# A change to a kernel

A Trainium2 kernel in Tile for eight cores. Each change is traced through the code before it is run; then its result is given, and at the end why.

## The inputs

From the reference program:

~~~python
kernel_name = 'mk_adj_preln_d2_adj_r2_941539'
~~~

The reference program's inputs, by name, type and shape, before any split over the cores:

~~~text
x: bfloat16 [5120, 64]
adj: bfloat16 [5120, 5120]
L0_gnn_W_u: bfloat16 [64, 64]
L0_gnn_diag_u: bfloat16 [2048]
L0_gnn_par_u: bfloat16 [2]
L0_gnn_W_i: bfloat16 [64, 64]
L0_gnn_diag_i: bfloat16 [3072]
L0_gnn_par_i: bfloat16 [2]
L0_gnn_ln_gamma: bfloat16 [64]
L0_gnn_ln_beta: bfloat16 [64]
L1_gnn_W1: bfloat16 [64, 64]
L1_gnn_wih1: bfloat16 [192, 64]
L1_gnn_whh1: bfloat16 [192, 64]
L1_gnn_bih1: bfloat16 [192]
L1_gnn_bhh1: bfloat16 [192]
L1_gnn_W2: bfloat16 [64, 64]
L1_gnn_wih2: bfloat16 [192, 64]
L1_gnn_whh2: bfloat16 [192, 64]
L1_gnn_bih2: bfloat16 [192]
L1_gnn_bhh2: bfloat16 [192]
~~~

## The kernel

This version passes the check below.

~~~python
import concourse.bass as bass
from concourse import mybir
from concourse.masks import make_identity
BF = mybir.dt.bfloat16
F32 = mybir.dt.float32
ACT = mybir.ActivationFunctionType
ALU = mybir.AluOpType
ENG = mybir.EngineType
G8 = [list(range(8))]
EPS = 1e-5
IN_FLIGHT = 3
BLKS = ((0, 1), (2, 3, 4))
NB = (2, 3)
CH = ((0, 1), (2, 3), (4,))
NC = (2, 2, 1)
CO = (0, 128, 256)
CW = (128, 128, 64)
def mov(c, hf):
    m0 = 256 * c + CW[c] * hf
    return slice(m0, m0 + CW[c])
def pieces(c):
    return ((0, 0, 128, 0), (1, 0, 128, 1)) if c < 2 else ((0, 0, 64, 0), (0, 64, 64, 1))
def input_shard_spec():
    c = ("core_a", "core_b", "hbm")
    return {"x": (c, None), "adj": (c, None)}
def bcast_rows(ap, n=128):
    return bass.AP(tensor=ap.tensor, offset=ap.offset, ap=[[0, n]] + list(ap.ap))
def flat(ap):
    return ap.rearrange("p b f -> p (b f)")
def kernel(tc, ins, outs):
    nc = tc.nc
    with tc.sbuf_pool(name="big", bufs=1) as big, tc.sbuf_pool(name="wk", bufs=1) as wk, tc.psum_pool(
        name="ps", bufs=1
    ) as psum:
        buf = {
            nm: [big.tile([128, 8, 64 * NB[c]], BF, name=f"{nm}{c}") for c in range(2)]
            for nm in ("rv", "tall")
        }
        buf["h2all"] = [big.tile([128, 8, 64], BF, name=f"h2all{b}") for b in range(5)]
        buf["h1all"] = [big.tile([128, 8, 64 * NC[c]], BF, name=f"h1all{c}") for c in range(3)]
        buf["oall"] = [big.tile([64, 8, 128 * NC[c]], BF, name=f"oall{c}") for c in range(3)]
        with tc.manual_schedule(
            engines={ENG.PE, ENG.DVE, ENG.Activation, ENG.Pool, ENG.SP}
        ), tc.collective(
            replica_groups=G8, shared_outs=[t[:] for ts in buf.values() for t in ts], sems=15
        ) as cc:
            body(tc, nc, ins, outs[0], big, wk, psum, buf, cc)
def body(tc, nc, ins, out, big, wk, psum, buf, cc):
    x, adj = ins["x"], ins["adj"]
    sem = iter(cc.sems)
    def bank(tag, shape, dt=F32, name="pt"):
        return psum.tile(shape, dt, name=name, tag=tag)
    def exchange(dst, src, **kw):
        k = next(sem)
        n = cc.remote_dma_broadcast_einops(dst[:], src, remote_sem=k, **kw)
        cc.wait_inc(k, n, acquire=[dst[:]])
    def mm(o, a, b, start, stop=True):
        nc.tensor.matmul(o, lhsT=a, rhs=b, start=start, stop=stop, skip_group_check=True)
    AG = dict(repeat="R p f -> S p R f")
    def after_ins(i, earlier):
        tc.add_manual_dep(
            i.ins,
            earlier.ins.name,
            mybir.DependencyInfo(mybir.DependencyClass.Sync, mybir.DependencyReason.DATA),
            reason="order of the transfers",
        )
    def small(dst, src):
        nc.sync.dma_start(out=dst, in_=src)
    zz = wk.tile([128, 512], BF, name="zz")
    nc.vector.memset(zz[:], 0.0)
    epsc = wk.tile([128, 1], F32, name="epsc")
    nc.vector.memset(epsc[:], EPS)
    warm = wk.tile([128, 1], F32, name="warm")
    nc.scalar.activation(warm[:], epsc[:], ACT.Sqrt)
    xo = wk.tile([128, 5, 64], BF, name="xo")
    small(xo[:], x[:, :].rearrange("(b p) f -> p b f", p=128))
    dg = wk.tile([40, 128], BF, name="dg")
    W0 = wk.tile([128, 64], BF, name="W0")
    par = wk.tile([128, 4], BF, name="par")
    gb = wk.tile([128, 2, 64], BF, name="gb")
    brow = wk.tile([12, 2, 64], BF, name="brow")
    wl = [
        (wk.tile([64, 64], BF, name=f"W{l}"), wk.tile([64, 6, 2, 64], BF, name=f"wcat{l}")) for l in range(2)
    ]
    def dup(ap, outer):
        return bass.AP(tensor=ap.tensor, offset=ap.offset, ap=outer + [[0, 2], [1, 64]])
    def gru_small(l):
        jobs = [lambda: small(wl[l][0][:], ins[f"L1_gnn_W{l + 1}"][:, :])]
        for i, nm in enumerate(("wih", "whh")):
            for h in range(2):
                jobs.append(
                    lambda i=i, nm=nm, h=h: small(
                        wl[l][1][:, 3 * i : 3 * i + 3, h, :],
                        ins[f"L1_gnn_{nm}{l + 1}"][:, :].rearrange("(g o) d -> o g d", g=3),
                    )
                )
        for i, nm in enumerate(("bih", "bhh")):
            r = 6 * l + 3 * i
            jobs.append(
                lambda r=r, nm=nm: small(
                    brow[r : r + 3, :, :], dup(ins[f"L1_gnn_{nm}{l + 1}"][:], [[64, 3]])
                )
            )
        return jobs
    after = {
        0: [
            lambda: small(dg[0:16, :], ins["L0_gnn_diag_u"][:].rearrange("(g p) -> g p", p=128)),
            lambda: small(dg[16:40, :], ins["L0_gnn_diag_i"][:].rearrange("(g p) -> g p", p=128)),
            lambda: small(par[:, 0:2], bcast_rows(ins["L0_gnn_par_u"][:])),
            lambda: small(par[:, 2:4], bcast_rows(ins["L0_gnn_par_i"][:])),
        ],
        1: [
            lambda: small(W0[0:64, :], ins["L0_gnn_W_u"][:, :]),
            lambda: small(W0[64:128, :], ins["L0_gnn_W_i"][:, :]),
        ],
        4: [
            lambda: small(gb[:, 0, :], bcast_rows(ins["L0_gnn_ln_gamma"][:])),
            lambda: small(gb[:, 1, :], bcast_rows(ins["L0_gnn_ln_beta"][:])),
        ],
    }
    after[15] = gru_small(0) + gru_small(1)
    L = [[None] * 8 for _ in range(2)]
    adj_dmas = []
    for c in (1, 0):
        w, c0 = 128 * NB[c], 128 * BLKS[c][0]
        for S in range(8):
            t = big.tile([128, 5, w], BF, name=f"L{c}{S}")
            d = nc.sync.dma_start(
                out=t[:], in_=adj[:, 640 * S + c0 : 640 * S + c0 + w].rearrange("(b p) j -> p b j", p=128)
            )
            if len(adj_dmas) >= IN_FLIGHT:
                after_ins(d, adj_dmas[-IN_FLIGHT])
            for j in after.get(len(adj_dmas), ()):
                j()
            adj_dmas.append(d)
            L[c][S] = t
    ident = wk.tile([128, 128], BF, name="ident")
    make_identity(nc, ident[:])
    bd = [[wk.tile([128, 3, 128], BF, name=f"bd{l}{i}") for i in range(2)] for l in range(2)]
    for l in range(2):
        for i in range(2):
            nc.gpsimd.memset(bd[l][i][:], 0.0)
    D = wk.tile([128, 40], F32, name="D")
    mk = wk.tile([128, 40], F32, name="mk")
    for hf in range(2):
        sl = slice(64 * hf, 64 * hf + 64)
        nc.vector.memset(mk[sl, 0:16], 1.0 - hf)
        nc.vector.memset(mk[sl, 16:40], 1.0 * hf)
    pid = nc.vector.partition_id()
    def spin(o, n, start=True):
        for _ in range(n):
            nc.tensor.matmul(o, lhsT=zz[:, 0:128], rhs=zz[:, 0 : o.shape[-1]], start=start, stop=True, skip_group_check=True)
    dum0 = bank("p0", [128, 512], name="dum")
    spin(dum0[:], 8)
    def ln_stats(src, nm, n):
        st = wk.tile([128, n, 6], F32, name=f"st{nm}")
        mv = wk.tile([128, n, 2], F32, name=f"mv{nm}")
        rstd = wk.tile([128, n], F32, name=f"rstd{nm}")
        for b in range(n):
            nc.vector.bn_stats(out=st[:, b, :], in_=src[:, b, :])
        for b in range(n):
            nc.vector.bn_aggr(out=mv[:, b, :], in_=st[:, b, :])
        nc.scalar.activation(rstd[:], mv[:, :, 1], ACT.Sqrt, bias=epsc[:])
        return mv, rstd, wk.tile([128, n, 64], F32, name=f"xc{nm}")
    def ln_relu(src, nm, n, out, between=None):
        mv, rstd, u = ln_stats(src, nm, n)
        nc.vector.tensor_tensor(u[:], src[:], mv[:, :, 0:1].to_broadcast([128, n, 64]), ALU.subtract)
        if between:
            between()
        nc.vector.reciprocal(rstd[:], rstd[:])
        nc.vector.scalar_tensor_tensor(
            out, u[:], 0.0, rstd[:].unsqueeze(2).to_broadcast([128, n, 64]), ALU.max, ALU.mult
        )
        return rstd
    P = [big.tile([128, 8, 64 * NB[c]], BF, name=f"P{c}") for c in range(2)]
    AT = [[None] * 5 for _ in range(8)]
    cnt = [0, 0]
    def transposes(c, S, act, only=None):
        for i, b in enumerate(BLKS[c]):
            if only is not None and i not in only:
                continue
            at = big.tile([128, 640], BF, name=f"AT{S}_{b}")
            j = cnt[0]
            if j < 6:
                tag = ("T0", "T1", "T2", "p0", "t1", "hB")[j]
            else:
                tag = ("T0", "T1", "T2", "p0")[(j - 6) % 4] if j < 36 else ("T2", "t0", "T0", "T1")[j - 36]
            pT = bank(tag, [128, 640], BF, name="pT")
            cnt[0] += 1
            for k in range(5):
                nc.tensor.transpose(
                    pT[:, 128 * k : 128 * k + 128], in_=L[c][S][:, k, 128 * i : 128 * i + 128], identity=ident[:]
                )
            (nc.vector.tensor_copy, nc.scalar.copy)[act[i]](at[:], pT[:])
            AT[S][b] = at
    def pass1(c, Ss):
        n = NB[c]
        tp = bank(f"t{cnt[1] % 2}", [128, len(Ss), n, 64], name="tp")
        cnt[1] += 1
        for s, S in enumerate(Ss):
            for k in range(5):
                for i in range(n):
                    mm(
                        tp[:, s, i, :],
                        L[c][S][:, k, 128 * i : 128 * i + 128],
                        e[:, k, :],
                        start=(s == 0 and i == 0 and k == 0),
                        stop=(k == 4),
                    )
        nc.vector.tensor_copy(P[c][:, Ss[0] : Ss[0] + len(Ss), :], tp[:].rearrange("p s b f -> p s (b f)"))
    def a2a(c):
        exchange(buf["rv"][c], P[c][:], rearrange="R p S f -> S p R f")
    def t_gather(c, tm):
        exchange(buf["tall"][c], tm[:], **AG)
    def tsum(c):
        ts = bank("p0", [128, 64 * NB[c]], name="tsum")
        for R in range(8):
            mm(ts[:], ident[:], buf["rv"][c][:, R, :], start=(R == 0), stop=(R == 7))
        tm = wk.tile([128, 64 * NB[c]], BF, name=f"tm{c}")
        nc.vector.tensor_copy(tm[:], ts[:])
        t_gather(c, tm)
    def tsum_pool(c):
        w, rv = 64 * NB[c], buf["rv"][c]
        a = wk.tile([128, 4, w], F32, name="tsa")
        tm = wk.tile([128, w], BF, name=f"tm{c}")
        nc.gpsimd.tensor_tensor(a[:], rv[:, 0:4, :], rv[:, 4:8, :], ALU.add)
        nc.gpsimd.tensor_tensor(a[:, 0:2, :], a[:, 0:2, :], a[:, 2:4, :], ALU.add)
        d = nc.gpsimd.tensor_tensor(tm[:], a[:, 0, :], a[:, 1, :], ALU.add)
        after_ins(d, adj_dmas[-2])
        t_gather(c, tm)
    dgp = bank("t0", [128, 40], BF, name="dgp")
    nc.tensor.transpose(dgp[:], in_=dg[:], identity=ident[0:40, 0:40])
    pp = wk.tile([128, 2], F32, name="pp")
    sd = wk.tile([128, 5], F32, name="sd")
    mo = wk.tile([128, 5], F32, name="mo")
    hd = wk.tile([128, 5, 2, 64], BF, name="hd")
    h = hd[:, :, 0, :]
    ln_relu(xo, "x", 5, h, lambda: nc.vector.tensor_copy(mo[:], mk[:, bass.ds(pid * 5, 5)]))
    nc.vector.tensor_copy(hd[:, :, 1, :], h)
    parv = par[:].rearrange("p (a b) -> p a b", b=2)
    nc.vector.tensor_tensor(pp[:], parv[:, :, 0], parv[:, :, 1], ALU.mult)
    nc.vector.tensor_scalar(D[:, 0:16], dgp[:, 0:16], pp[:, 0:1], None, ALU.mult)
    nc.vector.tensor_scalar(D[:, 16:40], dgp[:, 16:40], pp[:, 1:2], None, ALU.mult)
    nc.vector.tensor_copy(sd[:], D[:, bass.ds(pid * 5, 5)])
    transposes(1, 0, (1, 1, 1), (0, 1))
    hT0 = wk.tile([128, 5, 128], BF, name="hT0")
    hTp0 = bank("hB", [128, 5, 128], BF, name="hTp0")
    for b in range(5):
        nc.tensor.transpose(hTp0[:, b, :], in_=hd[:, b].rearrange("p v f -> p (v f)"), identity=ident[:])
    for b1, b2 in ((0, 3), (3, 5)):
        nc.vector.tensor_tensor(
            hT0[:, b1:b2, :], hTp0[:, b1:b2, :], mo[:, b1:b2].unsqueeze(2).to_broadcast([128, b2 - b1, 128]), ALU.mult
        )
    transposes(1, 0, (1, 1, 1), (2,))
    ep = bank("hA", [128, 5, 64], name="ep")
    e = wk.tile([128, 5, 64], BF, name="e")
    transposes(1, 1, (1, 1, 0), (0, 1))
    for b in range(5):
        mm(ep[:, b, :], hT0[:, b, :], W0[:], start=(b == 0))
    for b in range(5):
        nc.vector.scalar_tensor_tensor(e[:, b, :], ep[:, b, :], sd[:, b : b + 1], h[:, b, :], ALU.mult, ALU.add)
    transposes(1, 1, (1, 1, 0), (2,))
    base = wk.tile([128, 5, 64], F32, name="base")
    wT = {}
    def prep_T():
        wT["p"] = bank("p0", [128, 14, 64], BF, name="wTp")
        wT["b"] = bank("hA", [128, 10], name="wTb")
        for l in range(2):
            W, wcat = wl[l]
            for g in range(6):
                nc.tensor.transpose(
                    wT["p"][:, 7 * l + g, :],
                    in_=wcat[:, g].rearrange("p a b -> p (a b)"),
                    identity=ident[0:64, 0:64],
                )
            nc.tensor.transpose(wT["p"][0:64, 7 * l + 6, :], in_=W[:], identity=ident[0:64, 0:64])
        mm(wT["b"][:], brow[:].rearrange("p a b -> p (a b)"), cmb[:].rearrange("p l k -> p (l k)"), start=True)
    def prep1(l):
        o, wTp = 7 * l, wT["p"]
        WT = wk.tile([64, 2, 64], BF, name=f"WT{l}")
        nc.scalar.copy(WT[:], wTp[0:64, o + 6 : o + 7, :].to_broadcast([64, 2, 64]))
        wiT = wk.tile([64, 192], BF, name=f"wiT{l}")
        nc.scalar.copy(wiT[:], wTp[0:64, o : o + 3, :].rearrange("p g o -> p (g o)"))
        return WT, wiT
    def prep_h(l, copy):
        for hf in range(2):
            sl = slice(64 * hf, 64 * hf + 64)
            copy(bd[l][1][sl, :, sl], wT["p"][sl, 7 * l + 3 : 7 * l + 6, :])
    def prep2(l, WT, wiT, copy):
        Wcp = bank(("t1", "t0")[l], [128, 3, 64], name="Wcp")
        mm(Wcp[:].rearrange("p g o -> p (g o)"), WT[:].rearrange("p a b -> p (a b)"), wiT[:], start=True)
        def evac():
            for hf in range(2):
                sl = slice(64 * hf, 64 * hf + 64)
                copy(bd[l][0][sl, :, sl], Wcp[sl, :, :])
        return evac
    cmb = wk.tile([12, 2, 5], BF, name="cmb")
    idv = ident[0:12, 0:12].rearrange("p (l i g) -> p l i g", l=2, i=2)
    nc.gpsimd.tensor_tensor(cmb[:, :, 0], idv[:, :, 0, 0], idv[:, :, 1, 0], ALU.add)
    nc.gpsimd.tensor_tensor(cmb[:, :, 2], idv[:, :, 0, 1], idv[:, :, 1, 1], ALU.add)
    nc.gpsimd.tensor_scalar(cmb[:, :, 1], cmb[:, :, 2], -1.0, None, ALU.mult)
    nc.gpsimd.tensor_copy(cmb[:, :, 3], idv[:, :, 0, 2])
    nc.gpsimd.tensor_copy(cmb[:, :, 4], idv[:, :, 1, 2])
    bst = wk.tile([128, 2, 5], F32, name="bst")
    bsl = [bst[:, l, :] for l in range(2)]
    transposes(1, 2, (1, 0, 1))
    pass1(1, (0,))
    pass1(1, (1,))
    transposes(1, 3, (0, 1, 0))
    pass1(1, (2,))
    pass1(1, (3,))
    transposes(1, 4, (1, 0, 1))
    pass1(1, (4,))
    transposes(1, 5, (0, 1, 0))
    pass1(1, (5,))
    pass1(1, (6,))
    transposes(1, 6, (1, 0, 1))
    pass1(1, (7,))
    nc.gpsimd.tensor_tensor(base[:], xo[:], h, ALU.add)
    nc.gpsimd.tensor_tensor(base[:], base[:], gb[:, 1:2, :].to_broadcast([128, 5, 64]), ALU.add)
    a2a(1)
    pass1(0, (0,))
    transposes(1, 7, (0, 1, 0))
    pass1(0, (1,))
    tsum_pool(1)
    for S in range(5):
        transposes(0, S, (1, 0))
        pass1(0, (S + 2,))
    transposes(0, 5, (1, 0))
    pass1(0, (7,))
    a2a(0)
    for S in (6, 7):
        transposes(0, S, (1, 0))
    tall = buf["tall"]
    hh = {}
    for b, tag in ((0, "hA"), (1, "T2"), (2, "t0"), (3, "t1"), (4, "hB")):
        hh[b] = bank(tag, [128, 64], name="hh")[:]
    def pass2(cin, blks, Ss=range(8)):
        for k in blks:
            for S in Ss:
                for i, b in enumerate(BLKS[cin]):
                    mm(
                        hh[k],
                        AT[S][b][:, 128 * k : 128 * k + 128],
                        tall[cin][:, S, 64 * i : 64 * i + 64],
                        start=(cin == 1 and S == 0 and i == 0),
                        stop=(cin == 0 and S == 7 and b == BLKS[cin][-1]),
                    )
    pass2(1, (0,))
    tsum(0)
    pass2(1, (1, 2))
    pass2(1, (3,), range(3))
    pass2(0, (0, 1, 2))
    pass2(1, (3,), range(3, 8))
    pass2(0, (3,))
    pass2(1, (4,))
    pass2(0, (4,))
    hTs = [wk.tile([128, 320], BF, name=f"hT{l}") for l in range(2)]
    x1 = [wk.tile([128, NC[c], 64], F32, name=f"x1{c}") for c in range(3)]
    h2 = [wk.tile([128, 64], BF, name=f"h2{b}") for b in range(5)]
    x1d = [nc.dram_tensor(f"x1d{c}", [128 * NC[c], 64], F32)[:, :] for c in range(3)]
    x1p = [wk.tile([64, 2 * NC[c], 64], F32, name=f"x1p{c}") for c in range(3)]
    x1s = [None] * 3
    def x1_store(c, after):
        x1s[c] = nc.sync.dma_start(out=x1d[c].rearrange("(b p) f -> p b f", p=128), in_=x1[c][:])
        after_ins(x1s[c], after)
    def x1_load(c, after):
        ld = nc.sync.dma_start(out=x1p[c][:], in_=x1d[c].rearrange("(p b) f -> p b f", p=64))
        after_ins(ld, x1s[c])
        after_ins(ld, after)
    class Norm:
        def __init__(self, b):
            self.b = b
            self.x1 = x1[b // 2][:, b % 2, :]
            self.st = wk.tile([128, 2, 6], F32, name=f"st{b}")
            self.mv = wk.tile([128, 2, 2], F32, name=f"mv{b}")
            self.rs = wk.tile([128, 2], F32, name=f"rs{b}")
            self.u = [wk.tile([128, 64], F32, name=f"u{b}{j}") for j in range(2)]
        def S(self, j):
            nc.vector.bn_stats(out=self.st[:, j, :], in_=(hh[self.b], self.x1)[j])
        def A(self, j):
            nc.vector.bn_aggr(out=self.mv[:, j, :], in_=self.st[:, j, :])
        def Q(self, j):
            nc.scalar.activation(self.rs[:, j : j + 1], self.mv[:, j, 1:2], ACT.Sqrt, bias=epsc[:])
        def R(self, j):
            nc.vector.reciprocal(self.rs[:, j : j + 1], self.rs[:, j : j + 1])
        def C(self):
            nc.vector.scalar_tensor_tensor(
                self.u[0][:], hh[self.b], self.mv[:, 0, 0:1], gb[:, 0, :], ALU.subtract, ALU.mult
            )
        def X(self):
            nc.vector.scalar_tensor_tensor(
                self.x1, self.u[0][:], self.rs[:, 0:1], base[:, self.b, :], ALU.mult, ALU.add
            )
        def U(self):
            nc.vector.tensor_scalar(self.u[1][:], self.x1, self.mv[:, 1, 0:1], 0.0, ALU.subtract, ALU.max)
        def H(self, act):
            o, u, rs = h2[self.b][:], self.u[1][:], self.rs[:, 1:2]
            if act:
                self.last = nc.scalar.activation(o, u, ACT.Copy, scale=rs)
            else:
                self.last = nc.vector.tensor_scalar(o, u, rs, None, ALU.mult)
            exchange(buf["h2all"][self.b], o, **AG)
    class Layer:
        def __init__(self, l):
            self.l = l
            self.sp = [bank(("T0", "T1", "T2")[c], [128, CW[c]], name=f"sp{c}") for c in range(3)]
            self.T, self.rz, self.nn, self.nat = {}, {}, {}, {}
            self.cnt = [0, 0, 0]
            for c in range(3):
                for nm, dt in (("sT", BF), ("r", BF), ("q", F32), ("z", BF), ("omz", BF), ("n", BF), ("zh", BF), ("no", BF)):
                    self.T[nm, c] = wk.tile([128, CW[c]], dt, name=f"{nm}{l}{c}")
        def inn(self, blk, co, S0=0, S1=8):
            for S in range(S0, S1):
                if self.l == 0:
                    w = buf["h2all"][blk][:, S, :]
                else:
                    w = buf["h1all"][blk // 2][:, S, 64 * (blk % 2) : 64 * (blk % 2) + 64]
                k = self.cnt[co]
                self.cnt[co] += 1
                for hf in range(2):
                    mm(
                        self.sp[co][64 * hf : 64 * hf + 64, :],
                        w,
                        AT[S][blk][:, mov(co, hf)],
                        start=(k == 0),
                        stop=(k == 39),
                    )
        def gates(self, c):
            self.rz[c] = bank(("hA", "hB", "t0")[c], [128, 2, CW[c]], name=f"rz{c}")
        def gh(self, c):
            self.gates(c)
            cs = slice(CO[c], CO[c] + CW[c])
            for g in range(2):
                mm(self.rz[c][:, g, :], bd[self.l][1][:, g, :], hTs[self.l][:, cs], start=(g == 0), stop=False)
        def copy(self, c, copy):
            copy(self.T["sT", c][:], self.sp[c][:])
        def gi(self, c):
            sT, cs = self.T["sT", c], slice(CO[c], CO[c] + CW[c])
            self.gh(c)
            for g in range(2):
                mm(self.rz[c][:, g, :], bd[self.l][0][:, g, :], sT[:], start=False)
            nn = bank(("T0", "T1", "hA")[c], [128, 2, CW[c]], name=f"nn{c}")
            mm(nn[:, 0, :], bd[self.l][1][:, 2, :], hTs[self.l][:, cs], start=True)
            mm(nn[:, 1, :], bd[self.l][0][:, 2, :], sT[:], start=False)
            self.nn[c] = nn
        def r(self, c):
            nc.scalar.activation(self.T["r", c][:], self.rz[c][:, 0, :], ACT.Sigmoid, bias=bsl[self.l][:, 0:1])
        def z(self, c):
            nc.scalar.activation(self.T["z", c][:], self.rz[c][:, 1, :], ACT.Sigmoid, bias=bsl[self.l][:, 2:3])
        def omz(self, c):
            nc.scalar.activation(
                self.T["omz", c][:], self.rz[c][:, 1, :], ACT.Sigmoid, bias=bsl[self.l][:, 1:2], scale=-1.0
            )
        def q(self, c):
            t = self.T["q", c]
            nc.vector.scalar_tensor_tensor(
                t[:], self.nn[c][:, 0, :], bsl[self.l][:, 4:5], self.T["r", c][:], ALU.add, ALU.mult
            )
            nc.vector.tensor_tensor(t[:], t[:], self.nn[c][:, 1, :], ALU.add)
        def tanh(self, c):
            nc.scalar.activation(self.T["n", c][:], self.T["q", c][:], ACT.Tanh, bias=bsl[self.l][:, 3:4])
        def zh(self, c):
            nc.vector.tensor_tensor(
                self.T["zh", c][:], self.T["z", c][:], hTs[self.l][:, CO[c] : CO[c] + CW[c]], ALU.mult
            )
        def no(self, c):
            nc.vector.tensor_tensor(self.T["no", c][:], self.T["n", c][:], self.T["omz", c][:], ALU.mult)
        def nat_bank(self, c, tag):
            shape = [128, NC[c], 64] if self.l == 0 else [64, 2 * NC[c], 64]
            self.nat[c] = bank(tag, shape, name="nat")
        def to_rows(self, c, k):
            src = self.T[("zh", "no")[k], c]
            if self.l == 0:
                ps = [(b, p0, pw, hf, slice(0, pw)) for b, p0, pw, hf in pieces(c)]
            else:
                n = 2 * NC[c]
                ps = [(b, 32 * hf, 32, hf, slice(b, b + 31 * n + 1, n)) for b in range(n) for hf in range(2)]
            for pi, (b, p0, pw, hf, cs) in enumerate(ps):
                mm(
                    self.nat[c][p0 : p0 + pw, b, :],
                    src[:, cs],
                    ident[:, 64 * hf : 64 * hf + 64],
                    start=(k == 0 and (pi == 0 or (pi == 1 and pw < 128))),
                    stop=(k == 1),
                )
        def out(self, c):
            nat = self.nat[c]
            if self.l == 0:
                h1 = wk.tile([128, NC[c], 64], BF, name=f"h1{c}")
                nc.vector.tensor_relu(h1[:], nat[:])
                exchange(buf["h1all"][c], flat(h1[:]), **AG)
                return
            n, r0 = 2 * NC[c], 128 * CH[c][0]
            o = wk.tile([64, n, 64], BF, name=f"o{c}")
            nc.vector.scalar_tensor_tensor(o[:], nat[:], 0.0, x1p[c][:], ALU.max, ALU.add)
            oall = buf["oall"][c]
            exchange(oall, flat(o[:]), **AG)
            ov = out[:, :].rearrange("(s r) f -> s r f", s=8)[:, r0 : r0 + 64 * n, :]
            (nc.scalar if c == 2 else nc.sync).dma_start(out=ov.rearrange("s (p b) f -> p s (b f)", b=n), in_=oall[:])
        def chains(self, tags, fill):
            self.copy(0, nc.vector.tensor_copy)
            fill[0]()
            self.gi(0)
            self.r(0), self.z(0), self.omz(0)
            self.q(0), self.tanh(0), self.zh(0)
            fill[1]()
            self.copy(1, nc.scalar.copy)
            fill[2]()
            self.no(0)
            self.nat_bank(0, tags[0])
            self.to_rows(0, 0)
            self.to_rows(0, 1)
            self.gi(1)
            self.r(1), self.z(1), self.omz(1)
            if self.l == 0:
                self.out(0)
                self.q(1)
            else:
                self.q(1)
                self.out(0)
            fill[3]()
            self.copy(2, nc.scalar.copy)
            fill[4]()
            self.gi(2)
            self.tanh(1), self.zh(1), self.no(1)
            self.r(2), self.z(2), self.omz(2)
            self.q(2)
            self.nat_bank(1, tags[1])
            self.to_rows(1, 0)
            fill[5]()
            self.to_rows(1, 1)
            self.out(1)
            self.tanh(2), self.zh(2)
            self.no(2)
            self.nat_bank(2, tags[0])
            fill[6]()
            self.to_rows(2, 0)
            self.to_rows(2, 1)
            self.out(2)
    def own_rows(c):
        hTp = bank(("hA", "hB", "t0")[c], [128, CW[c]], name="hTp")
        for b, p0, w, hf in pieces(c):
            mm(hTp[64 * hf : 64 * hf + 64, :], h2[CH[c][b]][:], ident[:, p0 : p0 + w], start=True)
        return nc.vector.tensor_copy(hTs[0][:, CO[c] : CO[c] + CW[c]], hTp[:])
    N = [Norm(b) for b in range(5)]
    for tok in (
        "S00 A00 Q00 S01 C00 R00 A01 Q01 X0 C01 S10 R01 S02 A10 Q10 X1 U0 S11 R10 H0 A02 A11 Q11 Q02 S03 U1 C02 A03 Q03 "
        "T R11 H1 C03 R02 S04 X2 R03 A04 Q04 S12 X3 A12 Q12 C04 U2 S13 R12 W H2 R04 A13 Q13 V X4 U3 S14 R13 H3 A14 Q14 U4 R14 H4"
    ).split():
        if tok == "T":
            prep_T()
        elif tok == "W":
            w0 = prep1(0)
        elif tok == "V":
            w1 = prep1(1)
        elif tok[0] in "SAQR":
            getattr(N[int(tok[2])], tok[0])(int(tok[1]))
        elif tok[0] == "H":
            N[int(tok[1])].H(tok != "H4")
        else:
            getattr(N[int(tok[-1])], tok[0])()
    for c in range(3):
        x1_store(c, N[4].last)
    nc.scalar.copy(bst[:].rearrange("p l k -> p (l k)"), wT["b"][:])
    nc.scalar.activation(warm[:], N[4].rs[:, 1:2], ACT.Sigmoid)
    y = Layer(0)
    for co in range(3):
        y.inn(0, co)
    prep_h(0, nc.vector.tensor_copy)
    for co in range(2):
        y.inn(1, co)
    y.inn(2, 0)
    ev0 = prep2(0, *w0, nc.vector.tensor_copy)
    ev1 = prep2(1, *w1, nc.scalar.copy)
    y.inn(3, 0)
    x1_load(0, own_rows(0))
    ev0()
    y.inn(4, 0)
    prep_h(1, nc.scalar.copy)
    ev1()
    y2 = []
    def next_layer(S0, S1):
        if not y2:
            y2.append(Layer(1))
        for S in range(S0, S1):
            for blk in range(2):
                for co in range(3):
                    y2[0].inn(blk, co, S, S + 1)
    y.chains(
        ("p0", "t1"),
        (
            lambda: y.inn(2, 1),
            lambda: (y.inn(3, 1), y.inn(4, 1)),
            lambda: (
                x1_load(1, own_rows(1)),
                x1_load(2, own_rows(2)),
                y.inn(1, 2),
                y.inn(2, 2),
            ),
            lambda: (y.inn(3, 2), y.inn(4, 2)),
            lambda: None,
            lambda: None,
            lambda: next_layer(0, 4),
        ),
    )
    (y2,) = y2
    for c in range(3):
        cs = slice(CO[c], CO[c] + CW[c])
        nc.vector.tensor_tensor(hTs[1][:, cs], y.T["zh", c][:], y.T["no", c][:], ALU.add)
        nc.vector.tensor_relu(hTs[1][:, cs], hTs[1][:, cs])
    next_layer_rest = [(S, blk, co) for S in range(4, 8) for blk in range(2) for co in range(3)]
    for S, blk, co in next_layer_rest:
        y2.inn(blk, co, S, S + 1)
    for blk in (2, 3, 4):
        y2.inn(blk, 0)
    y2.chains(
        ("t1", "p0"),
        (
            lambda: y2.inn(2, 1),
            lambda: (y2.inn(3, 1), y2.inn(4, 1)),
            lambda: (y2.inn(2, 2), y2.inn(3, 2)),
            lambda: y2.inn(4, 2),
            lambda: None,
            lambda: None,
            lambda: None,
        ),
    )
~~~

## The check

Each version is built for the chip and then run in the instruction-level simulator with its race detector on. The run must end, and the outputs must be finite and agree with the reference within bounds. A version can fail by a data race, a semaphore race, a deadlock, NaN or inf, wrong values, a read of memory that it has not written, or a refusal by the build. The simulator fills memory that was never written with NaN and refuses most reads of bytes that still belong to an earlier tile. Tile gives a tile its slot at its first write; tiles of one tag take their slots in the order in which the code first writes them, while other ready work may be reordered; a deadlock over slots is found when the kernel is built.

## Change 1, to the kernel above

~~~diff
--- before.py
+++ after.py
@@ -78,28 +78,23 @@
     W0 = wk.tile([128, 64], BF, name="W0")
     par = wk.tile([128, 4], BF, name="par")
     gb = wk.tile([128, 2, 64], BF, name="gb")
-    brow = wk.tile([12, 2, 64], BF, name="brow")
+    brow = wk.tile([12, 64], BF, name="brow")
     wl = [
-        (wk.tile([64, 64], BF, name=f"W{l}"), wk.tile([64, 6, 2, 64], BF, name=f"wcat{l}")) for l in range(2)
+        (wk.tile([64, 64], BF, name=f"W{l}"), wk.tile([64, 6, 64], BF, name=f"wcat{l}")) for l in range(2)
     ]
-    def dup(ap, outer):
-        return bass.AP(tensor=ap.tensor, offset=ap.offset, ap=outer + [[0, 2], [1, 64]])
     def gru_small(l):
         jobs = [lambda: small(wl[l][0][:], ins[f"L1_gnn_W{l + 1}"][:, :])]
         for i, nm in enumerate(("wih", "whh")):
-            for h in range(2):
-                jobs.append(
-                    lambda i=i, nm=nm, h=h: small(
-                        wl[l][1][:, 3 * i : 3 * i + 3, h, :],
-                        ins[f"L1_gnn_{nm}{l + 1}"][:, :].rearrange("(g o) d -> o g d", g=3),
-                    )
+            jobs.append(
+                lambda i=i, nm=nm: small(
+                    wl[l][1][:, 3 * i : 3 * i + 3, :],
+                    ins[f"L1_gnn_{nm}{l + 1}"][:, :].rearrange("(g o) d -> o g d", g=3),
                 )
+            )
         for i, nm in enumerate(("bih", "bhh")):
             r = 6 * l + 3 * i
             jobs.append(
-                lambda r=r, nm=nm: small(
-                    brow[r : r + 3, :, :], dup(ins[f"L1_gnn_{nm}{l + 1}"][:], [[64, 3]])
-                )
+                lambda r=r, nm=nm: small(brow[r : r + 3, :], ins[f"L1_gnn_{nm}{l + 1}"][:].rearrange("(g o) -> g o", g=3))
             )
         return jobs
     after = {
@@ -118,7 +113,8 @@
             lambda: small(gb[:, 1, :], bcast_rows(ins["L0_gnn_ln_beta"][:])),
         ],
     }
-    after[15] = gru_small(0) + gru_small(1)
+    g0, g1 = gru_small(0), gru_small(1)
+    after[8], after[9], after[10], after[15] = g0[:3], g0[3:], g1[3:], g1[:3]
     L = [[None] * 8 for _ in range(2)]
     adj_dmas = []
     for c in (1, 0):
@@ -184,7 +180,7 @@
             if j < 6:
                 tag = ("T0", "T1", "T2", "p0", "t1", "hB")[j]
             else:
-                tag = ("T0", "T1", "T2", "p0")[(j - 6) % 4] if j < 36 else ("T2", "t0", "T0", "T1")[j - 36]
+                tag = ("T0", "T1", "T2", "p0")[(j - 6) % 4] if j < 36 else ("T2", "T1", "t0", "p0")[j - 36]
             pT = bank(tag, [128, 640], BF, name="pT")
             cnt[0] += 1
             for k in range(5):
@@ -228,6 +224,13 @@
         d = nc.gpsimd.tensor_tensor(tm[:], a[:, 0, :], a[:, 1, :], ALU.add)
         after_ins(d, adj_dmas[-2])
         t_gather(c, tm)
+    wst = wk.tile([128, 6], F32, name="wst")
+    wmv = wk.tile([128, 2], F32, name="wmv")
+    W0c = wk.tile([128, 64], BF, name="W0c")
+    cen = wk.tile([128, 64], BF, name="cen")
+    for hf in range(2):
+        sl = slice(64 * hf, 64 * hf + 64)
+        nc.gpsimd.tensor_scalar(cen[sl, :], ident[sl, sl], -1.0 / 64, None, ALU.add)
     dgp = bank("t0", [128, 40], BF, name="dgp")
     nc.tensor.transpose(dgp[:], in_=dg[:], identity=ident[0:40, 0:40])
     pp = wk.tile([128, 2], F32, name="pp")
@@ -242,6 +245,9 @@
     nc.vector.tensor_scalar(D[:, 0:16], dgp[:, 0:16], pp[:, 0:1], None, ALU.mult)
     nc.vector.tensor_scalar(D[:, 16:40], dgp[:, 16:40], pp[:, 1:2], None, ALU.mult)
     nc.vector.tensor_copy(sd[:], D[:, bass.ds(pid * 5, 5)])
+    nc.vector.bn_stats(out=wst[:], in_=W0[:])
+    nc.vector.bn_aggr(out=wmv[:], in_=wst[:])
+    nc.vector.tensor_scalar(W0c[:], W0[:], wmv[:, 0:1], None, ALU.subtract)
     transposes(1, 0, (1, 1, 1), (0, 1))
     hT0 = wk.tile([128, 5, 128], BF, name="hT0")
     hTp0 = bank("hB", [128, 5, 128], BF, name="hTp0")
@@ -253,41 +259,47 @@
         )
     transposes(1, 0, (1, 1, 1), (2,))
     ep = bank("hA", [128, 5, 64], name="ep")
+    hc = bank("t0", [128, 5, 64], name="hc")
     e = wk.tile([128, 5, 64], BF, name="e")
     transposes(1, 1, (1, 1, 0), (0, 1))
+    hcs = wk.tile([128, 5, 64], F32, name="hcs")
     for b in range(5):
-        mm(ep[:, b, :], hT0[:, b, :], W0[:], start=(b == 0))
+        mm(hc[:, b, :], hT0[:, b, :], cen[:], start=(b == 0))
     for b in range(5):
-        nc.vector.scalar_tensor_tensor(e[:, b, :], ep[:, b, :], sd[:, b : b + 1], h[:, b, :], ALU.mult, ALU.add)
+        mm(ep[:, b, :], hT0[:, b, :], W0c[:], start=(b == 0))
+    nc.scalar.copy(hcs[:], hc[:])
+    for b in range(5):
+        nc.vector.scalar_tensor_tensor(e[:, b, :], ep[:, b, :], sd[:, b : b + 1], hcs[:, b, :], ALU.mult, ALU.add)
     transposes(1, 1, (1, 1, 0), (2,))
     base = wk.tile([128, 5, 64], F32, name="base")
     wT = {}
-    def prep_T():
-        wT["p"] = bank("p0", [128, 14, 64], BF, name="wTp")
-        wT["b"] = bank("hA", [128, 10], name="wTb")
-        for l in range(2):
-            W, wcat = wl[l]
-            for g in range(6):
-                nc.tensor.transpose(
-                    wT["p"][:, 7 * l + g, :],
-                    in_=wcat[:, g].rearrange("p a b -> p (a b)"),
-                    identity=ident[0:64, 0:64],
-                )
-            nc.tensor.transpose(wT["p"][0:64, 7 * l + 6, :], in_=W[:], identity=ident[0:64, 0:64])
-        mm(wT["b"][:], brow[:].rearrange("p a b -> p (a b)"), cmb[:].rearrange("p l k -> p (l k)"), start=True)
+    def prep_T(l, tag):
+        W, wcat = wl[l]
+        wT[l] = bank(tag, [128, 7, 64], BF, name="wTp")
+        for g in range(3):
+            nc.tensor.transpose(wT[l][0:64, g, :], in_=wcat[:, g, :], identity=ident[0:64, 0:64])
+        for g in range(3, 6):
+            w2 = wcat[:, g : g + 1, :].to_broadcast([64, 2, 64])
+            nc.tensor.transpose(wT[l][:, g, :], in_=w2, identity=ident[0:64, 0:64])
+        nc.tensor.transpose(wT[l][0:64, 6, :], in_=W[:], identity=ident[0:64, 0:64])
+    def prep_b():
+        wT["b"] = bank("T2", [128, 10], name="wTb")
+        for hf in range(2):
+            mm(wT["b"][64 * hf : 64 * hf + 64, :], brow[:], cmb[:].rearrange("p l k -> p (l k)"), start=True)
+        nc.scalar.copy(bst[:].rearrange("p l k -> p (l k)"), wT["b"][:])
     def prep1(l):
-        o, wTp = 7 * l, wT["p"]
+        wTp = wT[l]
         WT = wk.tile([64, 2, 64], BF, name=f"WT{l}")
-        nc.scalar.copy(WT[:], wTp[0:64, o + 6 : o + 7, :].to_broadcast([64, 2, 64]))
+        nc.scalar.copy(WT[:], wTp[0:64, 6:7, :].to_broadcast([64, 2, 64]))
         wiT = wk.tile([64, 192], BF, name=f"wiT{l}")
-        nc.scalar.copy(wiT[:], wTp[0:64, o : o + 3, :].rearrange("p g o -> p (g o)"))
+        nc.scalar.copy(wiT[:], wTp[0:64, 0:3, :].rearrange("p g o -> p (g o)"))
         return WT, wiT
     def prep_h(l, copy):
         for hf in range(2):
             sl = slice(64 * hf, 64 * hf + 64)
-            copy(bd[l][1][sl, :, sl], wT["p"][sl, 7 * l + 3 : 7 * l + 6, :])
+            copy(bd[l][1][sl, :, sl], wT[l][sl, 3:6, :])
     def prep2(l, WT, wiT, copy):
-        Wcp = bank(("t1", "t0")[l], [128, 3, 64], name="Wcp")
+        Wcp = bank(("p0", "t0")[l], [128, 3, 64], name="Wcp")
         mm(Wcp[:].rearrange("p g o -> p (g o)"), WT[:].rearrange("p a b -> p (a b)"), wiT[:], start=True)
         def evac():
             for hf in range(2):
@@ -323,17 +335,22 @@
     transposes(1, 7, (0, 1, 0))
     pass1(0, (1,))
     tsum_pool(1)
-    for S in range(5):
+    for S in range(3):
         transposes(0, S, (1, 0))
-        pass1(0, (S + 2,))
-    transposes(0, 5, (1, 0))
-    pass1(0, (7,))
+        if S < 2:
+            pass1(0, (S + 2,))
+    for S in range(4, 8):
+        transposes(0, S - 1, (1, 0))
+        pass1(0, (S,))
     a2a(0)
-    for S in (6, 7):
-        transposes(0, S, (1, 0))
+    transposes(0, 7, (1, 0))
+    prep_T(0, "T0")
+    prep_b()
+    w0 = prep1(0)
+    prep_h(0, nc.vector.tensor_copy)
     tall = buf["tall"]
     hh = {}
-    for b, tag in ((0, "hA"), (1, "T2"), (2, "t0"), (3, "t1"), (4, "hB")):
+    for b, tag in ((0, "hA"), (1, "T1"), (2, "t0"), (3, "t1"), (4, "hB")):
         hh[b] = bank(tag, [128, 64], name="hh")[:]
     def pass2(cin, blks, Ss=range(8)):
         for k in blks:
@@ -346,12 +363,15 @@
                         start=(cin == 1 and S == 0 and i == 0),
                         stop=(cin == 0 and S == 7 and b == BLKS[cin][-1]),
                     )
-    pass2(1, (0,))
+    pass2(1, (0,), range(3))
     tsum(0)
+    pass2(1, (0,), range(3, 8))
+    ev0 = prep2(0, *w0, nc.scalar.copy)
+    ev0()
     pass2(1, (1, 2))
-    pass2(1, (3,), range(3))
+    pass2(1, (3,), range(1))
     pass2(0, (0, 1, 2))
-    pass2(1, (3,), range(3, 8))
+    pass2(1, (3,), range(1, 8))
     pass2(0, (3,))
     pass2(1, (4,))
     pass2(0, (4,))
@@ -372,28 +392,32 @@
         def __init__(self, b):
             self.b = b
             self.x1 = x1[b // 2][:, b % 2, :]
-            self.st = wk.tile([128, 2, 6], F32, name=f"st{b}")
+            self.st = wk.tile([128, 6], F32, name=f"st{b}")
             self.mv = wk.tile([128, 2, 2], F32, name=f"mv{b}")
             self.rs = wk.tile([128, 2], F32, name=f"rs{b}")
             self.u = [wk.tile([128, 64], F32, name=f"u{b}{j}") for j in range(2)]
+        def V(self, j):
+            nc.scalar.activation(self.u[1][:], hh[self.b], ACT.Square, accum_out=self.mv[:, 0, 1:2])
         def S(self, j):
-            nc.vector.bn_stats(out=self.st[:, j, :], in_=(hh[self.b], self.x1)[j])
+            nc.vector.bn_stats(out=self.st[:], in_=self.x1)
         def A(self, j):
-            nc.vector.bn_aggr(out=self.mv[:, j, :], in_=self.st[:, j, :])
+            nc.vector.bn_aggr(out=self.mv[:, 1, :], in_=self.st[:])
         def Q(self, j):
-            nc.scalar.activation(self.rs[:, j : j + 1], self.mv[:, j, 1:2], ACT.Sqrt, bias=epsc[:])
+            nc.scalar.activation(
+                self.rs[:, j : j + 1], self.mv[:, j, 1:2], ACT.Sqrt, bias=epsc[:], scale=(1.0 / 64, 1.0)[j]
+            )
         def R(self, j):
             nc.vector.reciprocal(self.rs[:, j : j + 1], self.rs[:, j : j + 1])
-        def C(self):
-            nc.vector.scalar_tensor_tensor(
-                self.u[0][:], hh[self.b], self.mv[:, 0, 0:1], gb[:, 0, :], ALU.subtract, ALU.mult
-            )
+        def C(self, j):
+            nc.vector.tensor_tensor(self.u[0][:], hh[self.b], gb[:, 0, :], ALU.mult)
         def X(self):
             nc.vector.scalar_tensor_tensor(
                 self.x1, self.u[0][:], self.rs[:, 0:1], base[:, self.b, :], ALU.mult, ALU.add
             )
-        def U(self):
-            nc.vector.tensor_scalar(self.u[1][:], self.x1, self.mv[:, 1, 0:1], 0.0, ALU.subtract, ALU.max)
+        def U(self, pool):
+            (nc.gpsimd if pool else nc.vector).tensor_scalar(
+                self.u[1][:], self.x1, self.mv[:, 1, 0:1], 0.0, ALU.subtract, ALU.max
+            )
         def H(self, act):
             o, u, rs = h2[self.b][:], self.u[1][:], self.rs[:, 1:2]
             if act:
@@ -545,37 +569,34 @@
         return nc.vector.tensor_copy(hTs[0][:, CO[c] : CO[c] + CW[c]], hTp[:])
     N = [Norm(b) for b in range(5)]
     for tok in (
-        "S00 A00 Q00 S01 C00 R00 A01 Q01 X0 C01 S10 R01 S02 A10 Q10 X1 U0 S11 R10 H0 A02 A11 Q11 Q02 S03 U1 C02 A03 Q03 "
-        "T R11 H1 C03 R02 S04 X2 R03 A04 Q04 S12 X3 A12 Q12 C04 U2 S13 R12 W H2 R04 A13 Q13 V X4 U3 S14 R13 H3 A14 Q14 U4 R14 H4"
+        "V00 C00 Q00 V01 R00 X0 Q01 C01 V02 S10 R01 Q02 A10 X1 U0 Q10 R02 S11 V03 R10 A11 C02 H0 U1 C03 Q11 X2 Q03 R11 R03 H1 "
+        "T S12 X3 V04 A12 S13 U2 Q12 A13 Q04 R12 U3 Q13 C04 H2 W R04 R13 X4 H3 S14 A14 U4 Q14 R14 H4"
     ).split():
-        if tok == "T":
-            prep_T()
-        elif tok == "W":
-            w0 = prep1(0)
-        elif tok == "V":
+        op, b = tok[0], int(tok[-1]) if len(tok) > 1 else 0
+        if op == "T":
+            prep_T(1, "t1")
+        elif op == "W":
             w1 = prep1(1)
-        elif tok[0] in "SAQR":
-            getattr(N[int(tok[2])], tok[0])(int(tok[1]))
-        elif tok[0] == "H":
-            N[int(tok[1])].H(tok != "H4")
+        elif op == "U":
+            N[b].U(b < 4)
+        elif op == "H":
+            N[b].H(b < 4)
+        elif op == "X":
+            N[b].X()
         else:
-            getattr(N[int(tok[-1])], tok[0])()
+            getattr(N[b], op)(int(tok[1]))
     for c in range(3):
         x1_store(c, N[4].last)
-    nc.scalar.copy(bst[:].rearrange("p l k -> p (l k)"), wT["b"][:])
     nc.scalar.activation(warm[:], N[4].rs[:, 1:2], ACT.Sigmoid)
     y = Layer(0)
+    ev1 = prep2(1, *w1, nc.scalar.copy)
     for co in range(3):
         y.inn(0, co)
-    prep_h(0, nc.vector.tensor_copy)
     for co in range(2):
         y.inn(1, co)
     y.inn(2, 0)
-    ev0 = prep2(0, *w0, nc.vector.tensor_copy)
-    ev1 = prep2(1, *w1, nc.scalar.copy)
     y.inn(3, 0)
-    x1_load(0, own_rows(0))
-    ev0()
+    own_rows(0)
     y.inn(4, 0)
     prep_h(1, nc.scalar.copy)
     ev1()
@@ -593,8 +614,8 @@
             lambda: y.inn(2, 1),
             lambda: (y.inn(3, 1), y.inn(4, 1)),
             lambda: (
-                x1_load(1, own_rows(1)),
-                x1_load(2, own_rows(2)),
+                own_rows(1),
+                own_rows(2),
                 y.inn(1, 2),
                 y.inn(2, 2),
             ),
@@ -608,7 +629,7 @@
     for c in range(3):
         cs = slice(CO[c], CO[c] + CW[c])
         nc.vector.tensor_tensor(hTs[1][:, cs], y.T["zh", c][:], y.T["no", c][:], ALU.add)
-        nc.vector.tensor_relu(hTs[1][:, cs], hTs[1][:, cs])
+        x1_load(c, nc.vector.tensor_relu(hTs[1][:, cs], hTs[1][:, cs]))
     next_layer_rest = [(S, blk, co) for S in range(4, 8) for blk in range(2) for co in range(3)]
     for S, blk, co in next_layer_rest:
         y2.inn(blk, co, S, S + 1)
~~~

### Trace

1. Hunks in order.
 - `brow` [12,2,64] becomes [12,64]; `wcat` [64,6,2,64] becomes [64,6,64]; the doubled loads go.
 - The GRU loads move to keys 8, 9, 10 and 15.
 - Transposes 36–39 take tags T2, T1, t0, p0.
 - New tiles `wst`, `wmv`, `W0c`, `cen`, `hcs`; a new PSUM tile `hc` on t0.
 - `prep_T` is split per layer (T0, t1); `prep_b` uses T2; `Wcp` uses p0 and t0.
 - Transposes and pass1 of c=0 are reordered; `hh[1]` moves to T1; pass2 is resplit.
 - `Norm` gets `V`, drops the mean, and may run `U` on Pool; the token string is new.
 - `x1_load` moves after the ReLU of `hTs[1]`.

2. Loads. `gru_small` now yields W, wih, whh, bih, bhh, five jobs. `g0[:3]`, `g0[3:]`, `g1[3:]`, `g1[:3]` cover all ten. Keys 8, 9, 10, 15 lie in 0..15 and miss 0, 1, 4. `brow` rows are r = 0, 3, 6, 9, three each, so all twelve are written; each source is (g o) → [3,64], matching. `wcat[:, 0:3]` and `[3:6]` are both filled. No unwritten byte remains.

3. Centring. Does LN without a mean keep its value? `W0c` subtracts from each row of `W0` that row's mean over 64 outputs, so `hT0.T @ W0c` has zero mean per token. `cen` is identity minus 1/64 in both halves: `ident[sl, sl]` is the diagonal block for 0:64 and 64:128. `hT0` has one half zeroed by `mo`, so `hc` is h minus its mean once, not twice. `e` = sd·ep + hcs is centred up to bf16 rounding; pass1, the sum over cores and pass2 mix rows only, so the mean of `hh` stays about zero. `base` still takes uncentred `h`, as the residual needs. Both -1/64 and 63/64 are exact in bf16.

4. `V` writes the sum of squares to `mv[:, 0, 1:2]`; `Q` with j=0 uses scale 1/64 and bias eps, which is the variance; j=1 keeps 1.0. `C` is hh·gamma, and X multiplies by rs[:,0] and adds base. `mv[:, 0, 0]` is never written; its old readers (`C`) are gone, and U reads `mv[:, 1, 0:1]`, from A. The numbers agree.

5. Token run. Block 0: V00 C00 Q00 R00 X0 S10 A10 U0 Q10 R10 H0. Block 2: V02 Q02 R02 C02 X2 S12 A12 U2 Q12 R12 H2. Block 4: V04 Q04 C04 R04 X4 S14 A14 U4 Q14 R14 H4. Blocks 1 and 3 also keep write before read. `int(tok[-1])` is skipped for T and W by `len(tok) > 1`. V's junk in `u[1]` (ACT) precedes U through V→Q→R→X→S→A→U, besides the tracked write-after-write.

6. Could V (ACT) and C (DVE) read one `hh` bank together? The Trainium skill's PSUM page says two reading engines on one bank and quadrant do collide. Both act on one pool tile, and Tile serializes same-bank pairs of two engines within a tensor; no bypass of that is printed. The same holds for `prep1(0)` on ACT and `prep_h(0)` on DVE reading `wT[0]`.

7. Transposes of c=0. S=0,1,2 give j 24..29; the second loop's S-1 = 3..6 gives 30..37; transposes(0,7) gives 38, 39. pass1(0,·) runs 0, 1, then 2, 3, then 4..7: all eight before `a2a(0)`. Sixteen pass1 calls use t0/t1, the last t0 at cnt 14, before j=38.

8. Slots.
 - T0: j=34, `wT[0]`, `sp0`; `wT[0]` is drained by prep1(0) and prep_h(0), both before `Layer(0)`.
 - T2: j=36, `wTb`, `sp2`; the `bst` copy sits inside prep_b.
 - T1: j=37, `hh[1]`, `sp1`; C01 frees it.
 - t0: dgp, `hc`, pass1 tiles, j=38, `hh[2]`, `Wcp` of layer 1, `hTp2`, `rz2`. `hcs` is copied before the first pass1, and ev1 comes before own_rows(2).
 - p0: j=39, tsum, `Wcp` of layer 0, `nat0`; `tm` is copied within tsum, ev0 follows directly.
 - t1: cnt 15, `hh[3]`, `wT[1]`, `nat1`. Token T stands after V03 and C03; prep_h(1) precedes the chains.
 - hA: ep, `hh[0]`, the `hTp` of `own_rows(0)`. hB: `hTp0`, `hh[4]`, the `hTp` of `own_rows(1)`.
 Each successor's writer stands after the last reader of its predecessor, and no reader waits on later PE work. No cycle.

9. `prep_b`: two matmuls, lhsT [12,64], into partitions 0:64 and 64:128, both `start=True`. The PSUM page puts the zero region at bank × written quadrants, so the second leaves the first alone. `cmb` and `bst` are created before the call; the bias copy covers 128 rows.

10. `prep_T`: g<3 writes partitions 0:64 only; prep1 reads `[0:64, 0:3]` and `[0:64, 6:7]`. g = 3..5 must fill 128 partitions for prep_h. Their source is `wcat[:, g : g + 1, :].to_broadcast([64, 2, 64])`, a three-dimensional operand with step 0. Two copies of 64 columns give 128 output rows, identical halves, so `bd[l][1]` gets the right blocks. Is the form accepted by `nc.tensor.transpose`? The SBUF page describes an operand as a start with step/count pairs in four dimensions, where later dims are element steps, so step 0 fits the encoding. The FWL column step limits also admit 0. Whether the builder compares `in_.shape[1]` with 128 is not printed; elsewhere flattened operands are used. This remains open.

11. prep2(0) on PE stands after tsum(0); `w0` is set before, and `bd[0][0]` was zeroed by Pool at the start. pass2 block 0 is split range(3) and 3..8, start only at S=0; block 3 is split 1 and 1..8. Every product is issued once, and the split groups hold their own banks.

12. Pool operands: U reads `x1`, `mv` and writes `u`, all SBUF, so Pool's PSUM ban is not met. `cen` reads `ident` after make_identity; same partitions, with a tracked dependency. U needs A from DVE, a cross-engine edge Tile makes.

13. `x1_load` keeps `after_ins(ld, x1s[c])`, so the DRAM bytes are stored first; its new anchor is the ReLU on DVE, which never waits on the `x1` loads. `x1p[c]` is read only in y2's `out`, later. The loads for c=0,1,2 precede the output DMAs on SP; no loop of waits.

14. Semaphores: 2 + 2 + 5 + 3 + 3 = 15 exchanges, unchanged. Space: wcat saves 1536 bytes and brow 128, while `hcs` adds 1280 and the others about 290; net near zero.

15. Weighing: numerics, bank order, token order and load coverage close. The riskiest new access is the V/C pair on one `hh` bank, closed by Tile's serialization within a tile; the sole open point is the broadcast transpose operand, a possible build refusal. The forecast is a pass.

Verdict before the run: it passes the check (chance of passing: 73 in 100).

### Result

The version was refused by the build.

~~~text
AssertionError: matmul: the stationary operand (lhsT) lowers to [[384, 64], [0, 2], [1, 64]], which must be a [K, M] pattern with exactly one free dimension (got 3 dims including the partition dim); slice or rearrange lhsT so its free dims merge (the compiler back end: "RHS AP can only have one free dimension")
~~~

## Trying a fix

The message gives the stationary operand as [[384, 64], [0, 2], [1, 64]]. `wcat` is now [64, 6, 64], so its partition step is 6 * 64 = 384 over 64 partitions; `.to_broadcast([64, 2, 64])` in `prep_T` adds the step 0 with count 2 before the 64 columns. `nc.tensor.transpose` passes `in_` as lhsT, which may have one free dimension, and steps 0 and 1 cannot merge. Step 10 left the form open. The new line `w2 = wcat[:, g : g + 1, :].to_broadcast([64, 2, 64])` set it off; the old `wcat` stored both halves. This repair uses 128 contiguous stationary columns without the second load. Two copies on Pool from the single load supply them for `whh` and allow the flattened form that passed before. No other changed lhsT carries a broadcast: `brow[:]` and `WT` are contiguous.

~~~diff
--- before.py
+++ after.py
@@ -276,10 +276,14 @@
     def prep_T(l, tag):
         W, wcat = wl[l]
+        w2 = wk.tile([64, 3, 2, 64], BF, name=f"w2{l}")
+        for v in range(2):
+            nc.gpsimd.tensor_copy(w2[:, :, v, :], wcat[:, 3:6, :])
         wT[l] = bank(tag, [128, 7, 64], BF, name="wTp")
         for g in range(3):
             nc.tensor.transpose(wT[l][0:64, g, :], in_=wcat[:, g, :], identity=ident[0:64, 0:64])
         for g in range(3, 6):
-            w2 = wcat[:, g : g + 1, :].to_broadcast([64, 2, 64])
-            nc.tensor.transpose(wT[l][:, g, :], in_=w2, identity=ident[0:64, 0:64])
+            nc.tensor.transpose(
+                wT[l][:, g, :], in_=w2[:, g - 3].rearrange("p a b -> p (a b)"), identity=ident[0:64, 0:64]
+            )
         nc.tensor.transpose(wT[l][0:64, 6, :], in_=W[:], identity=ident[0:64, 0:64])
     def prep_b():
~~~

Each `w2[:, g - 3]` flattens to [[384, 64], [1, 128]], one free dimension, and both halves hold the same 64 columns, so `prep_h` reads all 128 rows. The copies wait only for the `whh` load and earlier Pool work, none of which waits on `prep_T`. Two tiles of 768 bytes per partition are added, and the tiles counted leave room. The remaining risk is a fault that the refusal hid, such as `U` on Pool or the new bank order. Chance of passing: 80 in 100.

The patched version passed the check.

The run confirms that the flattened operand builds and agrees with the reference; the patched version was not run on a chip. The patch cures the fault and keeps the single load. It gives back the 1536 bytes saved on `wcat` and makes the transposes for g = 3 to 5 wait on Pool. "none of which waits on `prep_T`" is false for layer 1: `U0` needs `hh[0]`, whose matmuls stand behind `prep_T(0)` on PE.

## Why change 1 failed

The deciding rule comes from the builder's message: a stationary operand must be a [K, M] pattern with exactly one free dimension. Two neighbouring dimensions merge only when the outer step equals the inner extent, here 64, and a repeat has step 0.

Before the change the two copies lay side by side in memory, so `wcat[:, g].rearrange("p a b -> p (a b)")` merged to 128 columns.

On a chip. The build refuses this version, so no program exists and nothing reaches a chip.

The trace in hindsight. Step 10 found the deciding line and asked about its form, then left it open; step 15 forecast a pass over it. It argued that "step 0 fits the encoding" from the general four-dimensional operand, and that the FWL column step limits "admit 0". Neither says how many free dimensions a stationary operand may have. The only builder check it considered was a comparison of `in_.shape[1]` with 128.

It noted that "elsewhere flattened operands are used" but drew no rule from that. The removed call flattened `wcat[:, g]`, and in the kernel before the change `brow[:]`, `WT[:]` and `hd[:, b]` are flattened too before serving as lhsT or `in_`. Asking whether `w2` could be flattened would have shown that the new operand differs from every form that had passed.

Step 8's slot lists are incomplete. For p0 it stops at `nat0`, but `nat2` of layer 0 follows, since `nat_bank(2, tags[0])` reuses the tag, and then `nat1` of layer 1, whose tags are ("t1", "p0"). For t1 it stops at `nat1`, but `nat0` and `nat2` of layer 1 follow. The lists for T0, T1, hA and hB also leave out the tiles of `gi` and `gates`: `nn` for chunks 0, 1 and 2 on T0, T1 and hA, and `rz` for chunks 0 and 1 on hA and hB. The patched version passed, so the omissions hid no fault.

To carry over. When a change replaces a duplicated copy in memory by a step-0 broadcast in the stationary operand of a matmul, or in the `in_` of a `nc.tensor.transpose`, write out its [step, count] pairs and see whether the free dimensions merge: the builder requires a stationary operand with exactly one.
